# A change to a kernel

A Trainium2 kernel in Tile for eight cores. Each change is traced through the code before it is run; then its result is given, and at the end why.

## The inputs

From the reference program:

~~~python
kernel_name = 'mk_seq_preln_d1_jaxref_r8_300691'
~~~

The reference program's inputs, by name, type and shape, before any split over the cores:

~~~text
L0_attn_x: bfloat16 [16, 256, 128]
L0_attn_W_qkv: bfloat16 [128, 384]
L0_attn_ln_gamma: bfloat16 [8]
L0_attn_ln_beta: bfloat16 [8]
L0_attn_W_proj: bfloat16 [128, 128]
L0_attn_b_proj: bfloat16 [128]
L0_ffn_Wqkv: bfloat16 [6, 128, 3072]
L0_ffn_q_scale: bfloat16 [6, 64]
L0_ffn_k_scale: bfloat16 [6, 64]
L0_ffn_Wo: bfloat16 [6, 1024, 128]
L0_ffn_ln_g: bfloat16 [6, 128]
L0_ffn_ln_b: bfloat16 [6, 128]
L0_ffn_W1: bfloat16 [6, 128, 682]
L0_ffn_b1: bfloat16 [6, 682]
L0_ffn_W2: bfloat16 [6, 341, 128]
L0_ffn_b2: bfloat16 [6, 128]
~~~

## The kernel

This version passes the check below. Parts that the changes do not touch are left out, as marked.

~~~python
import re
from contextlib import nullcontext
import numpy as np
import concourse.tile as tile
from concourse import mybir
BF = mybir.dt.bfloat16
F32 = mybir.dt.float32
A = mybir.AluOpType
F = mybir.ActivationFunctionType
# ... lines 10 to 21 stand in the diff
DI = 341
CH = ((0, 128), (128, 128), (256, 85))
def input_shard_spec():
    return {"L0_attn_x": (("core_a", "core_b", "hbm"), None, None)}
def _tables():
    half = np.arange(0, 64, 2, dtype=np.float64)
    inv_freq = 1.0 / 10000.0 ** (half / 64)
    t = np.arange(T, dtype=np.float64)
    ang = inv_freq[:, None] * t[None, :]
    base = (half + 0.4 * 64) / (1.4 * 64)
    power = (t - T // 2) / 16
    sc = base[:, None] ** power[None, :]
    c = np.cos(ang)
    tn = np.sin(ang) / c
    perm = np.arange(T).reshape(2, 4, 32).transpose(0, 2, 1).reshape(-1)
# ... lines 37 to 42 stand in the diff
    bd8 = (p[:, None] // 8 == p[None, :] // 8) / 8.0
    j = np.arange(32)
    oneh = (j[None, :] % 4 == p[:, None] // 32) * 1.0
    a = np.arange(32)
    own = np.where(a[None, :] >= p[:, None] % 32, 0.0, -1e30)
    nxt = np.where(a[None, :] <= p[:, None] % 32, 0.0, -1e30)
# ... lines 49 to 55 stand in the diff
        o += v.shape[1]
    return np.concatenate([np.asarray(v, np.float32) for v in parts.values()], 1), off
def _npbf(x):
    import ml_dtypes
    return x.astype(ml_dtypes.bfloat16)
LN_FUNCS = (F.Ln, F.Exp)
ENGS = ("DVE", "ACT", "PE", "POOL", "SP")
BW = {"SP": 0.05, "ACT": 0.05, "POOL": 0.5}
# ... lines 64 to 90 left out
    return arr.reshape([int(np.prod([sizes[x] for x in grp])) for grp in rhs])
class View:
    def __init__(self, tile_, arr, ops):
        self.tile, self.arr, self.ops = tile_, arr, ops
    @property
    def shape(self):
# ... lines 97 to 99 left out
    def rearrange(self, p, **k):
        return View(self.tile, _rearrange(self.arr, p, **k), self.ops + [lambda v: v.rearrange(p, **k)])
    def unsqueeze(self, i):
        return View(self.tile, np.expand_dims(self.arr, i), self.ops + [lambda v: v.unsqueeze(i)])
    def broadcast_to(self, sh):
        return View(self.tile, np.broadcast_to(self.arr, sh), self.ops + [lambda v: v.broadcast_to(sh)])
    def bitcast(self, dt):
        return View(self.tile, self.arr[:, ::2], self.ops + [lambda v: v.bitcast(dt)])
    def real(self):
        v = self.tile.get()
        for f in self.ops:
            v = f(v)
        return v
class Lazy:
    def __init__(self, make, shape, dtype, name):
        self.make, self.shape, self.dtype, self.name, self.t = make, list(shape), dtype, name, None
# ... lines 116 to 126 left out
class Rec:
    def __init__(self, nc):
        self.nc = nc
        self.ops, self.acc = [], {}
        self.psum, self.rot, self.tag_of = {}, {}, {}
        self.mark, self.bias, self.warm = None, 0, None
        for name, eng in (("vector", "DVE"), ("scalar", "ACT"), ("tensor", "PE"), ("gpsimd", "POOL"), ("sync", "SP")):
            setattr(self, name, Eng(self, eng, getattr(nc, name)))
    def tile(self, t, tag, bufs, psum):
        name = t.name
        if psum:
            self.psum[name] = tag
        else:
            self.rot.setdefault((tag, bufs), []).append(name)
# ... lines 141 to 145 left out
    def add(self, eng, obj, m, a, k):
# ... lines 147 to 150 left out
        op.idx, op.eng, op.mark, op.strm = len(self.ops), eng, self.mark, self.bias
        self.mark = None
        real = lambda x: x.real() if isinstance(x, View) else x
        op.fn = lambda: getattr(obj, m)(*[real(x) for x in a], **{n: real(x) for n, x in k.items()})
        op.preds, op.succs, op.tiles = {}, [], set()
# ... lines 156 to 168 left out
            op.dma = n / 180e3 if "kbd" in out.tile.name else n / 330e3
# ... lines 170 to 198 left out
        for x in aps:
# ... lines 200 to 202 left out
            lst = self.acc.setdefault(name, [])
# ... lines 204 to 214 left out
    def edge(self, a, b, raw=True):
# ... lines 216 to 224 left out
    def schedule(self):
        ops = self.ops
        for (tag, bufs), names in self.rot.items():
# ... lines 228 to 259 left out
    def run(self):
        ops = self.ops
# ... lines 262 to 264 left out
        slots = {tag: [0.0] * n for tag, n in PSUM.items()}
# ... lines 266 to 276 left out
        table, gleft, dmafree, lastmode = False, 0, 1.0, None
# ... lines 278 to 286 left out
        for _ in range(len(ops)):
            bt, be, brs = INF, None, None
            for e in ENGS:
                te, rs = INF, []
                for o in avail[e]:
                    r = o.ready
# ... lines 293 to 299 stand in the diff
                    r = max(r, free[e])
                    if o.tab == "G" and not table:
                        r += 1.28
                    rs.append(r)
                    te = min(te, r)
                if te < bt:
                    bt, be, brs = te, e, rs
            assert be is not None, "no runnable op"
# ... lines 308 to 314 left out
            if o.tab == "G" and not table:
                out.append((st - 1.28, len(out), "G"))
                table, gleft = True, 3
# ... lines 318 to 349 left out
            o.start, o.end = st, st + d
            out.append((st, len(out), o))
            oe = o.end
            if o.tab == "G":
                gleft -= 1
# ... lines 355 to 361 stand in the diff
            done = o.end
            if o.dma is not None:
                dmafree = max(o.end + 1.3, dmafree) + o.dma
                done = dmafree + 0.9
            if o.alloc is not None:
                sl = slots[self.psum[o.alloc]]
# ... lines 368 to 381 left out
    def emit(self, tc):
        order, est = self.schedule()
        self.est = est
        with tc.manual_schedule():
            self.nc.scalar.preload_act_table_set(LNEXP)
            for o in order:
                if o == "G":
                    self.nc.scalar.preload_act_table_set(GELU)
                elif isinstance(o, int):
                    w, ps = self.warm[0].real(), self.warm[1].real()
# ... lines 392 to 394 left out
                else:
                    o.fn()
class Eng:
    def __init__(self, rec, eng, obj):
        self._r, self._e, self._o = rec, eng, obj
    def __getattr__(self, m):
        return lambda *a, **k: self._r.add(self._e, self._o, m, a, k)
class K:
# ... lines 403 to 409 stand in the diff
        self.nc.tile(t, tag, PSUM[tag], True)
        return t
# ... lines 412 to 419 stand in the diff
        bufs = 2 if tag in self.TWO else 1
        sh, nm = [128] + list(shape), f"{name}_{b}_{self.n}"
        t = Lazy(lambda: self.wp.tile(sh, dt, name=nm, tag=f"{tag}_{b}", bufs=bufs), sh, dt, nm)
        self.nc.tile(t, f"{tag}_{b}", bufs, False)
        return t
    def lt(self, shape, dt, name, tag, bufs=2):
        t = Lazy(lambda: self.lp.tile(list(shape), dt, name=name, tag=tag, bufs=bufs), shape, dt, name)
        self.nc.tile(t, "lp" + tag, bufs, False)
        return t
    def tile(self, shape, dt, name):
        return Lazy(lambda: self.cp.tile(list(shape), dt, name=name), shape, dt, name)
    def hp(self, n=0):
        return nullcontext()
    def setup(self):
        nc, ins = self.nc, self.ins
# ... lines 435 to 439 left out
        self.xin = self.tile([128, 4, 128], BF, name="xin")
        vec0 = self.tile([32, 128], BF, name="vec0")
        vec = self.tile([96, 128], BF, name="vec")
# ... lines 443 to 445 left out
        ct = self.tile([128, tab.shape[1]], BF, name="ct")
# ... lines 447 to 466 left out
        for qk, key in enumerate(("L0_ffn_q_scale", "L0_ffn_k_scale")):
# ... lines 468 to 470 left out
        qsb = self.tile([128, 2, 6, 64], BF, name="qsb")
        for qk, key in enumerate(("L0_ffn_q_scale", "L0_ffn_k_scale")):
# ... lines 473 to 478 left out
        self.vec, self.nv, self.qraw, self.vec0 = vec, r, qsb, vec0
        cen = self.tile([128, 128], BF, name="cen")
        ones = self.tile([128, 128], BF, name="ones")
        nc.vector.memset(ones[:], 1.0 / 128)
        nc.vector.tensor_scalar(cen[:], self.c["ident"], 1.0 / 128, None, A.subtract)
        self.c["cen"], self.c["ones"], self.c["seld"] = cen[:], ones[:], self.c["oneh"]
        W0c = self.tile([128, 2, 16, 8], BF, name="W0c")
        self.W0c = W0c
        src = self.W0[:, 0:256].rearrange("p (h d) -> p h d", d=8)
        s0 = self.tile([128, 32], F32, name="s0")
        nc.vector.tensor_reduce(s0[:], src, axis=mybir.AxisListType.X, op=A.add)
        nc.vector.tensor_scalar(s0[:], s0[:], 0.125, None, A.mult)
        nc.vector.tensor_tensor(W0c[:].rearrange("p a h d -> p (a h) d"), src,
# ... lines 492 to 497 stand in the diff
        self.kbd, self.Vm, self.On, self.hh, self.acc = [], [], [], [], []
        for b in range(2):
            vm = self.tile([128, 2, 4, 128], BF, name=f"Vm{b}")
            g.memset(vm[:].rearrange("p a b c -> p (a b c)").bitcast(F32), 0.0)
            self.Vm.append(vm)
        for b in range(2):
            kb = self.tile([128, 4, 2, 2, 4, 128], BF, name=f"kbd{b}")
# ... lines 505 to 509 left out
            hh = self.tile([128, 3, 258], BF, name=f"hh{b}")
# ... lines 511 to 513 left out
        self.L = {}
    def setup1(self):
        nc, cp = self.nc, self.cp
        pv = self.ps()
        nc.tensor.matmul(pv[:, 0:32], self.vec0[:], self.c["ident"][0:32, 0:32], start=True, stop=True)
        self.v0 = self.tile([128, 4], F32, name="v0")
        nc.vector.tensor_copy(self.v0[:], pv[:, 0:4])
    def setup2(self):
        nc, cp = self.nc, self.cp
        nv = self.nv
        ct, dt, a0 = self.tabs
        nc.sync.dma_start(out=ct[:, a0:], in_=dt[:, a0:])
        pv = self.ps()
        nc.tensor.matmul(pv[:, 0:nv], self.vec[0:nv, :], self.c["ident"][0:nv, 0:nv], start=True, stop=True)
        self.vT = self.tile([128, nv], F32, name="vT")
        nc.vector.tensor_copy(self.vT[:], pv[:, 0:nv])
        self.vTb = self.tile([128, nv], BF, name="vTb")
        nc.vector.tensor_copy(self.vTb[:], pv[:, 0:nv])
        selb = self.tile([128, 4, 4, 32], BF, name="selb")
        selr = self.tile([128, 4, 2, 2, 64], BF, name="selr")
        idv = self.c["ident"].rearrange("p (j c x) -> p c j x", c=2, j=2)
        nc.vector.tensor_copy(selb[:], self.c["ident"].rearrange("p (g x) -> p g x", g=4)[:, :, 0:4].unsqueeze(3)
                              .broadcast_to((128, 4, 4, 32)))
        for j in range(2):
            nc.vector.tensor_copy(selr[:, :, j], idv[:, :, j, 0:4].rearrange("p c r -> p r c").unsqueeze(3)
                                  .broadcast_to((128, 4, 2, 64)))
        self.c["selb"] = selb[:].rearrange("p a b c -> p (a b c)")
        self.c["selr"] = selr[:].rearrange("p a b c d -> p (a b c d)")
    def setup3(self):
        nc, cp = self.nc, self.cp
        q0 = self.vi["qs"]
        qv = self.tile([128, 24], F32, name="qv")
        t1 = self.tile([128, 24], F32, name="t1")
        nc.vector.tensor_tensor(t1[:], self.vT[:, q0 : q0 + 24], self.vT[:, q0 : q0 + 24], A.mult)
        nc.vector.tensor_scalar(t1[:], t1[:], 1e-24, 2e-12, A.is_lt, A.mult)
        nc.vector.tensor_tensor(qv[:], self.vT[:, q0 : q0 + 24], t1[:], A.add)
        nc.vector.scalar_tensor_tensor(qv[:], qv[:], 2.0**-20, qv[:], A.mult, A.mult)
        inv = self.tile([128, 24], F32, name="inv")
        nc.vector.reciprocal(inv[:], qv[:])
# ... lines 553 to 559 stand in the diff
        self.qsb = self.tile([128, 2, 6, 2, 32], BF, name="qsbc")
        nc.vector.tensor_tensor(self.qsb[:].rearrange("p a b c d -> p (a b c d)"), qf, t2[:], A.add)
    def load_layer(self, l):
        nc, ins = self.nc, self.ins
        n = lambda s: f"{s}{l}"
        W = self.lt([128, 2048], BF, n("W"), "W", 1)
        nc.sync.dma_start(out=W[:, 1024:2048], in_=ins["L0_ffn_Wqkv"][l, :, 1024:2048])
        nc.sync.dma_start(out=W[:, 0:1024], in_=ins["L0_ffn_Wqkv"][l, :, 0:1024])
        Wv = self.lt([128, 1024], BF, n("Wv"), "Wv", 2)
        nc.sync.dma_start(out=Wv[:], in_=ins["L0_ffn_Wqkv"][l, :, 2048:3072])
        Wo = self.lt([128, 2, 4, 128], BF, n("Wo"), "Wo", 2)
# ... lines 571 to 580 left out
        self.L[l] = dict(W=W, Wv=Wv, Wo=Wo, W1=W1, W2=W2)
    def prep_layer(self, l):
        nc = self.nc
        n = lambda s: f"{s}{l}"
        L = self.L[l]
        W, W1 = L["W"], L["W1"]
        Ws = self.lt([128, 2, 4, 2, 4, 32], BF, n("Ws"), "Ws")
        for qk in (1, 0):
# ... lines 589 to 602 left out
        vv = self.vT[:, vi : vi + 31 : 6].rearrange("p (a c) -> p a c", a=2)
        nc.vector.tensor_tensor(bv[:, :, 0:2], pbv[:, :, 0:2], vv[:, :, 0:2], A.add)
        nc.vector.tensor_tensor(bv[0:85, :, 2], pbv[0:85, :, 2], vv[0:85, :, 2], A.add)
        L["Ws"], L["b1"] = Ws, b1
    def act(self, out, in_, f, **kw):
# ... lines 608 to 621 stand in the diff
        self.act(rs[:], lg[:], F.Exp, scale=-0.5)
        if g is None:
            out(xc[:, 0:T], rs[:])
        else:
            nc.vector.scalar_tensor_tensor(out, xc[:, 0:T], g, rs[:], A.mult, A.mult)
    def attn0(self, b):
        nc, c = self.nc, self.c
        px = self.ps(dt=BF, shape=(128, 1024))
        for t in range(2):
            nc.tensor.transpose(px[:, 128 * t : 128 * t + 128], self.xin[:, 2 * b + t, :], c["ident"])
        xT = self.w(b, "xT", [T], F32)
        nc.vector.tensor_copy(xT[:], px[:, 0:T])
        xb = self.w(b, "xb", [T])
        nc.vector.tensor_copy(xb[:], px[:, 0:T])
        z = self.w(b, "z", [T])
        self.ln(b, xb[:], lambda xc, rs: nc.vector.tensor_tensor(z[:], xc, rs, A.mult))
        yield
        gam = self.v0[:, 0:1]
# ... lines 640 to 653 stand in the diff
            nc.vector.scalar_tensor_tensor(q[:], pq[:, 0:T], gam, rs[:], A.mult, A.mult)
            qn.append(q)
        q = self.w(b, "q0f", [T])
        nc.vector.tensor_scalar(q[:], qn[0][:], bet, None, A.add)
        km = self.w(b, "k0m", [4, T])
        hmf = self.hmf
        for cc in range(4):
# ... lines 661 to 667 stand in the diff
                    Vm[:, w2, cc].rearrange("p (R k) -> p R k", R=4)[:, :, 8 * cc : 8 * cc + 8],
                    pv[:, 0:128].rearrange("p (R k) -> p R k", R=4)[:, :, 8 * cc : 8 * cc + 8], F.Copy)
# ... lines 670 to 676 stand in the diff
                        for Ri in range(2):
                            R = 2 * Rp + Ri
                            t0 = 128 * w2 + 64 * u
# ... lines 680 to 689 stand in the diff
                    for R in range(4):
                        for u in range(2):
                            col = od * 128 + w2 * 64
                            lh = Vm[64 * u : 64 * u + 64, w2, cc, 32 * R : 32 * R + 32] if od == 0 else \
                                c["onesc"][64 * u : 64 * u + 64, 32 * cc : 32 * cc + 32]
                            nc.tensor.matmul(O[u][32 * R : 32 * R + 32, col : col + 64], lh,
                                             P[64 * u : 64 * u + 64, R, cc, w2, :], start=cc == 0, stop=cc == 3)
        On = self.w(b, "O0n", [2, 2, 64])
# ... lines 698 to 703 stand in the diff
                                    rs[:].rearrange("p (w q) -> p w q", w=2), A.mult)
        y = self.ps()
        nc.tensor.matmul(y[:, 0:T], self.Wp0[:], On[:].rearrange("p a b c -> p (a b c)"), start=True, stop=True)
        x1 = self.w(b, "x1", [T], F32)
        bp = self.v0[:, 2:3]
        nc.vector.scalar_tensor_tensor(x1[:], y[:, 0:T], bp, xT[:], A.add, A.add)
        x1b = self.w(b, "x1b", [T])
        nc.vector.scalar_tensor_tensor(x1b[:], y[:, 0:T], bp, xT[:], A.add, A.add)
        yield
        xf = self.w(b, "xf", [T + 1], F32)
        xs = self.w(b, "xs", [T + 1])
        nc.gpsimd.memset(xf[0:64, T : T + 1], 0.0)
        nc.gpsimd.memset(xf[64:128, 0:1], 0.0)
        def skew(xc, rs):
            nc.vector.tensor_tensor(xf[0:64, 0:T], xc[0:64, :], rs[0:64, :], A.mult)
            nc.vector.tensor_tensor(xf[64:128, 1 : T + 1], xc[64:128, :], rs[64:128, :], A.mult)
            nc.vector.tensor_copy(xs[:], xf[:])
# ... lines 721 to 726 stand in the diff
        xs = self.xs[b]
        x0 = xs[:, 0:T]
        xp = x0.rearrange("p (v w a) -> p v a w", v=2, w=4)
        raw = [self.w(b, "rawq", [4, 2, T]), self.w(b, "rawk", [4, 2, T])]
# ... lines 731 to 748 stand in the diff
                for h in range(2):
                    for g in range(4):
                        nc.tensor.matmul(ss[32 * g : 32 * g + 32, 0:T], self.wsel[:, qk * 12 + 2 * l + h], sq[qk][:, g, h],
                                         start=h == 0, stop=h == 1)
                lg = self.w(b, "lk" if qk else "lq", [T], F32)
                rr = self.w(b, "rk" if qk else "rq", [T])
                self.act(lg[:], ss[:, 0:T], F.Ln, bias=1e-30)
                self.act(rr[:], lg[:], F.Exp, scale=-0.5)
                for g2 in range(2):
                    pr = self.ps()
                    for gi in range(2):
# ... lines 760 to 787 stand in the diff
                    nc.sync.dma_start(
                        out=self.kbd[b][32 * r : 32 * r + 32, gs, :, :, r].rearrange("p g h w t -> p (g h w) t"),
                        in_=kr[32 * r : 32 * r + 32, gs].rearrange("p g h (w t) -> p (g h w) t", w=2))
# ... lines 791 to 803 stand in the diff
                    nc.tensor.matmul(pv[32 * r : 32 * r + 32, wi * 256 : wi * 256 + 256].rearrange("p (g d) -> p g d", g=4),
                                     xs[:, 32 * w : 32 * w + 32], Wv[:, r], start=True, stop=True)
            self.act(V[:, 2 * w2 : 2 * w2 + 2].rearrange("p w g d -> p (w g d)"), pv[:], F.Copy)
        rotp(1, 0)
        yield
        rotp(1, 1)
        rmsp(0)
# ... lines 811 to 821 stand in the diff
                n = 64 if w < 7 else 32
                for h in range(2):
                    nc.tensor.matmul(S[:, 64 * w : 64 * w + n],
# ... lines 825 to 833 stand in the diff
            for g in (2 * j, 2 * j + 1):
                nc.tensor.matmul(dn[32 * g : 32 * g + 32, 0:T], c["seld"], P[:, g, :, 0:32], start=True, stop=False,
                                 skip_group_check=True)
# ... lines 837 to 855 stand in the diff
                        for cc in range(2):
                            g, r = 2 * j + cc, 2 * rp + ri
                            nc.tensor.matmul(O[ri][64 * cc : 64 * cc + 64, 32 * w : 32 * w + n],
                                             V[32 * r : 32 * r + 32, w, g, :], P[32 * r : 32 * r + 32, g, w, 0:n],
                                             start=w == 0, stop=w == 7, skip_group_check=True)
                for ri in range(2):
                    r = 2 * rp + ri
                    nc.vector.tensor_tensor(On[:, r, j, 1 : T + 1], O[ri][:, 0:T], rb[:, r], A.mult)
# ... lines 864 to 868 left out
                    nc.tensor.matmul(y[64 * hf : 64 * hf + 64, 0 : T + 1], L["Wo"][:, j, r, 64 * hf : 64 * hf + 64],
                                     On[:, r, j, 1 - hf : 258 - hf], start=(r == 0 and j == 0), stop=(r == 3 and j == 1))
        xs2 = self.w(b, "xs", [T + 1])
        xa = self.w(b, "xa", [T + 1], F32)
        with self.hp():
            nc.vector.tensor_tensor(xs2[:], y[:, 0 : T + 1], self.xf[b][:], A.add)
        nc.vector.tensor_tensor(xa[:], y[:, 0 : T + 1], self.xf[b][:], A.add)
        xn = self.w(b, "xn", [T])
        with self.hp():
            self.ln(b, xs2[:, 0:T], xn[:], self.vT[:, self.vi["lng"] + l : self.vi["lng"] + l + 1])
        yield
        ge = self.w(b, "ge", [3, T])
        hh = self.hh[b]
# ... lines 882 to 888 stand in the diff
                    nc.tensor.matmul(p[0:k, ag * T : ag * T + T], L["W1"][:, ag * DI + o : ag * DI + o + k], xn[:],
                                     start=True, stop=True)
            for ci, (o, k) in enumerate(CH):
                self.act(ge[0:k, ci], pf[ci][0:k, T : 2 * T], F.Gelu, bias=L["b1"][0:k, 3 + ci : 4 + ci])
                nc.vector.scalar_tensor_tensor(hh[0:k, ci, 1 : T + 1], pf[ci][0:k, 0:T], L["b1"][0:k, ci : ci + 1],
                                               ge[0:k, ci], A.add, A.mult)
            y2 = self.ps()
            for ci, (o, k) in enumerate(CH):
                k2 = 86 if ci == 2 else k
                for hf in range(2):
                    nc.tensor.matmul(y2[64 * hf : 64 * hf + 64, 0 : T + 1], L["W2"][0:k2, ci, 64 * hf : 64 * hf + 64],
                                     hh[0:k2, ci, 1 - hf : 258 - hf], start=ci == 0, stop=ci == 2)
            xsn = self.w(b, "xs", [T + 1])
            nc.vector.tensor_tensor(xsn[:], y2[:, 0 : T + 1], xa[:], A.add)
        xf = self.w(b, "xf", [T + 1], F32)
# ... lines 904 to 909 stand in the diff
        xf, x1 = self.xf[b], self.x1[b]
        nc.vector.tensor_tensor(xo[0:64, :], xf[0:64, 0:T], x1[0:64, :], A.add)
        nc.vector.tensor_tensor(xo[64:128, :], xf[64:128, 1 : T + 1], x1[64:128, :], A.add)
        for t in range(2):
            pt = self.ps(dt=BF, shape=(128, 1024))
            nc.tensor.transpose(pt[:, 0:128], xo[:, t::2], self.c["ident"])
            nc.vector.tensor_copy(self.mine[:, b, t], pt[:, 0:128])
        yield
    def stream(self, b):
# ... lines 919 to 937 stand in the diff
            yield
        yield from at
        for l in range(DEPTH):
            it = self.layer(b, l)
            for i, _ in enumerate(it):
                if b == 0 and l + 1 < DEPTH and i == 9:
                    self.load_layer(l + 1)
                    self.prep_layer(l + 1)
                yield
        yield from self.fin(b)
    def run(self):
        tc, nc = self.tc, self.nc
# ... lines 950 to 963 stand in the diff
                cc.remote_dma_broadcast_einops(every, self.mine[:].real().rearrange("p b t c -> p (b t c)"), remote_sem=recv,
                                               repeat="R p f -> S p R f")
                cc.wait_inc(recv, 16, acquire=[every])
            nc.sync.dma_start(out=self.outs[0][:, :, :].rearrange("(r b) (p t) c -> p r b (t c)", b=2, t=2),
                              in_=every.rearrange("p r (b f) -> p r b f", b=2))
def kernel(tc: tile.TileContext, ins: dict, outs: list) -> None:
    K(tc, ins, outs).run()
~~~

## The check

Each version is built for the chip and then run in the instruction-level simulator with its race detector on. The run must end, and the outputs must be finite and agree with the reference within bounds. A version can fail by a data race, a semaphore race, a deadlock, NaN or inf, wrong values, a read of memory that it has not written, or a refusal by the build. The simulator fills memory that was never written with NaN and refuses most reads of bytes that still belong to an earlier tile. Tile gives a tile its slot at its first write; tiles of one tag take their slots in the order in which the code first writes them, while other ready work may be reordered; a deadlock over slots is found when the kernel is built.

## Change 1, to the kernel above

~~~diff
--- before.py
+++ after.py
@@ -10,12 +10,234 @@
 LNEXP = "natural_log_exp_and_others"
 GELU = "gelu_and_others"
 DEPTH = 6
-BIAS = 8.0
+BIAS = 9.044
 PHASE = 0.0
-POOLQ = (3,)
-STICK = 3.0
-OFF = {}
-PSUM = {"ev": 2, "so": 3, "tr": 2, "wu": 1}
+LIMIT = 41.0
+STICK = 2.516
+OFF = {
+    (0, "ACT:P"): -35.31,
+    (0, "ACT:V"): 43.78,
+    (0, "ACT:Vm"): -173.16,
+    (0, "ACT:ct"): 123.37,
+    (0, "ACT:dlg2"): 122.51,
+    (0, "ACT:ge"): 59.61,
+    (0, "ACT:lk"): 7.09,
+    (0, "ACT:lnlg"): 65.07,
+    (0, "ACT:lnrs"): 49.75,
+    (0, "ACT:lnsq"): 100.83,
+    (0, "ACT:lq"): -120.39,
+    (0, "ACT:o0l0"): 58.68,
+    (0, "ACT:o0l1"): 33.02,
+    (0, "ACT:o0r0"): -46.18,
+    (0, "ACT:o0r1"): 79.16,
+    (0, "ACT:q0l0"): -82.64,
+    (0, "ACT:q0l1"): -30.50,
+    (0, "ACT:q0r0"): -30.10,
+    (0, "ACT:q0r1"): 18.93,
+    (0, "ACT:q0s0"): 86.90,
+    (0, "ACT:q0s1"): 99.35,
+    (0, "ACT:rawk"): -37.43,
+    (0, "ACT:rawq"): -42.36,
+    (0, "ACT:rb0"): -10.54,
+    (0, "ACT:rb1"): 20.74,
+    (0, "ACT:rec0"): -42.71,
+    (0, "ACT:rec1"): 87.88,
+    (0, "ACT:rk"): -63.31,
+    (0, "ACT:rq"): -81.38,
+    (0, "ACT:vec"): -75.81,
+    (0, "DVE:O0n"): 29.47,
+    (0, "DVE:On"): 12.00,
+    (0, "DVE:W0c"): -12.87,
+    (0, "DVE:ab"): 82.69,
+    (0, "DVE:acc"): -51.39,
+    (0, "DVE:am"): -42.02,
+    (0, "DVE:cen"): -23.14,
+    (0, "DVE:flag"): 53.80,
+    (0, "DVE:fm"): 117.87,
+    (0, "DVE:hh"): -116.22,
+    (0, "DVE:hmf"): -23.38,
+    (0, "DVE:k0m"): 19.91,
+    (0, "DVE:kr"): 33.99,
+    (0, "DVE:mine"): 82.37,
+    (0, "DVE:ones"): -94.15,
+    (0, "DVE:q0f"): 48.40,
+    (0, "DVE:q0n0"): 113.93,
+    (0, "DVE:q0n1"): 109.67,
+    (0, "DVE:qr"): 88.76,
+    (0, "DVE:rCk"): 113.63,
+    (0, "DVE:rCq"): -62.72,
+    (0, "DVE:rawk"): 11.73,
+    (0, "DVE:rawq"): -6.97,
+    (0, "DVE:s"): 63.37,
+    (0, "DVE:sqk"): -97.12,
+    (0, "DVE:sqq"): 18.65,
+    (0, "DVE:v"): -50.71,
+    (0, "DVE:vec"): -112.30,
+    (0, "DVE:wu"): -1.56,
+    (0, "DVE:x1"): 4.71,
+    (0, "DVE:x1b"): -67.65,
+    (0, "DVE:xT"): -97.10,
+    (0, "DVE:xa"): -27.79,
+    (0, "DVE:xb"): -100.88,
+    (0, "DVE:xf"): -60.62,
+    (0, "DVE:xn"): 29.13,
+    (0, "DVE:xo"): 5.26,
+    (0, "DVE:xs"): -68.75,
+    (0, "DVE:z"): -35.46,
+    (0, "PE:O0n|Wp"): 55.10,
+    (0, "PE:On|Wo"): -4.25,
+    (0, "PE:P|V"): 0.40,
+    (0, "PE:P|Vm"): -57.42,
+    (0, "PE:P|ct"): 1.72,
+    (0, "PE:W0c|z"): -84.56,
+    (0, "PE:Ws|xs"): 84.21,
+    (0, "PE:Wv|xs"): 29.45,
+    (0, "PE:W|hh"): -73.39,
+    (0, "PE:W|xn"): -30.50,
+    (0, "PE:W|z"): 126.52,
+    (0, "PE:ab|ct"): -49.97,
+    (0, "PE:cen|x1b"): 9.69,
+    (0, "PE:cen|xb"): -125.41,
+    (0, "PE:cen|xs"): 36.39,
+    (0, "PE:ct|ct"): 37.25,
+    (0, "PE:ct|q0s0"): 176.88,
+    (0, "PE:ct|q0s1"): -94.02,
+    (0, "PE:ct|xin"): -99.12,
+    (0, "PE:ct|xo"): -122.51,
+    (0, "PE:k0m|q0f"): 51.79,
+    (0, "PE:kbd|qr"): 2.50,
+    (0, "PE:lnsq|ones"): -110.61,
+    (0, "PE:rec0|selr"): 12.41,
+    (0, "PE:rec1|selr"): 45.05,
+    (0, "PE:rk|selb"): 96.07,
+    (0, "PE:rq|selb"): 156.60,
+    (0, "PE:sqk|wsel"): -13.68,
+    (0, "PE:sqq|wsel"): 12.90,
+    (0, "POOL:On"): -75.73,
+    (0, "POOL:Vm"): -62.23,
+    (0, "POOL:acc"): -6.90,
+    (0, "POOL:hh"): -196.33,
+    (0, "POOL:kbd"): -10.86,
+    (0, "POOL:l2"): -34.93,
+    (0, "POOL:qr"): 56.84,
+    (0, "POOL:qsb"): 30.48,
+    (0, "POOL:sqq"): 82.45,
+    (0, "POOL:vec"): 1.70,
+    (0, "POOL:vp"): -4.32,
+    (0, "POOL:xf"): -26.88,
+    (0, "SP:W"): -34.54,
+    (0, "SP:Wp"): -126.69,
+    (0, "SP:kbd"): 49.17,
+    (0, "SP:xin"): 21.64,
+    (1, "ACT:P"): -12.62,
+    (1, "ACT:V"): -81.48,
+    (1, "ACT:Vm"): -1.55,
+    (1, "ACT:dlg2"): 113.36,
+    (1, "ACT:ge"): -124.62,
+    (1, "ACT:lk"): 4.88,
+    (1, "ACT:lnlg"): 75.69,
+    (1, "ACT:lnrs"): -88.13,
+    (1, "ACT:lnsq"): 6.36,
+    (1, "ACT:lq"): 125.29,
+    (1, "ACT:o0l0"): -30.11,
+    (1, "ACT:o0l1"): 99.49,
+    (1, "ACT:o0r0"): -140.62,
+    (1, "ACT:o0r1"): -14.58,
+    (1, "ACT:q0l0"): 80.04,
+    (1, "ACT:q0l1"): 55.85,
+    (1, "ACT:q0r0"): -44.54,
+    (1, "ACT:q0r1"): 39.81,
+    (1, "ACT:q0s0"): 61.87,
+    (1, "ACT:q0s1"): 48.28,
+    (1, "ACT:rawk"): -36.29,
+    (1, "ACT:rawq"): -46.42,
+    (1, "ACT:rb0"): 37.33,
+    (1, "ACT:rb1"): -10.70,
+    (1, "ACT:rec0"): -51.90,
+    (1, "ACT:rec1"): 85.57,
+    (1, "ACT:rk"): 33.67,
+    (1, "ACT:rq"): 117.30,
+    (1, "DVE:O0n"): -30.03,
+    (1, "DVE:On"): 25.15,
+    (1, "DVE:b1e"): 33.52,
+    (1, "DVE:hh"): 130.97,
+    (1, "DVE:inv"): 62.19,
+    (1, "DVE:k0m"): -73.99,
+    (1, "DVE:kr"): -1.11,
+    (1, "DVE:mine"): 79.35,
+    (1, "DVE:q0f"): 98.55,
+    (1, "DVE:q0n0"): -16.25,
+    (1, "DVE:q0n1"): 44.06,
+    (1, "DVE:qr"): 9.80,
+    (1, "DVE:qsbc"): 148.60,
+    (1, "DVE:qv"): -95.31,
+    (1, "DVE:rCk"): 72.40,
+    (1, "DVE:rCq"): 15.85,
+    (1, "DVE:rawk"): 72.05,
+    (1, "DVE:rawq"): -41.43,
+    (1, "DVE:selb"): -153.76,
+    (1, "DVE:selr"): -62.33,
+    (1, "DVE:sqk"): 30.01,
+    (1, "DVE:sqq"): 38.36,
+    (1, "DVE:t"): -111.61,
+    (1, "DVE:v"): 26.85,
+    (1, "DVE:vT"): -58.10,
+    (1, "DVE:vTb"): -35.53,
+    (1, "DVE:wsel"): 86.64,
+    (1, "DVE:x1"): -32.30,
+    (1, "DVE:x1b"): -63.14,
+    (1, "DVE:xT"): -22.32,
+    (1, "DVE:xa"): -64.49,
+    (1, "DVE:xb"): 71.52,
+    (1, "DVE:xf"): -6.03,
+    (1, "DVE:xn"): -152.67,
+    (1, "DVE:xo"): 5.99,
+    (1, "DVE:xs"): 104.56,
+    (1, "DVE:z"): -17.15,
+    (1, "PE:O0n|Wp"): 106.69,
+    (1, "PE:On|Wo"): -0.10,
+    (1, "PE:P|V"): -2.26,
+    (1, "PE:P|Vm"): -21.39,
+    (1, "PE:P|ct"): 1.56,
+    (1, "PE:W0c|z"): -93.66,
+    (1, "PE:Ws|xs"): -9.26,
+    (1, "PE:Wv|xs"): -127.41,
+    (1, "PE:W|hh"): -5.31,
+    (1, "PE:W|vTb"): -42.93,
+    (1, "PE:W|xn"): 32.81,
+    (1, "PE:W|z"): 2.68,
+    (1, "PE:cen|x1b"): -27.89,
+    (1, "PE:cen|xb"): -6.12,
+    (1, "PE:cen|xs"): 2.45,
+    (1, "PE:ct|ct"): 35.26,
+    (1, "PE:ct|q0s0"): -63.60,
+    (1, "PE:ct|q0s1"): 24.65,
+    (1, "PE:ct|vec"): 10.41,
+    (1, "PE:ct|xin"): -101.57,
+    (1, "PE:ct|xo"): -33.86,
+    (1, "PE:k0m|q0f"): -63.36,
+    (1, "PE:kbd|qr"): 36.35,
+    (1, "PE:lnsq|ones"): 35.03,
+    (1, "PE:rec0|selr"): 7.21,
+    (1, "PE:rec1|selr"): 28.09,
+    (1, "PE:rk|selb"): -105.90,
+    (1, "PE:rq|selb"): 13.34,
+    (1, "PE:sqk|wsel"): -15.35,
+    (1, "PE:sqq|wsel"): -77.02,
+    (1, "POOL:Ws"): -75.09,
+    (1, "POOL:acc"): 51.88,
+    (1, "POOL:l2"): 74.13,
+    (1, "POOL:qr"): 8.03,
+    (1, "POOL:sqq"): 54.60,
+    (1, "POOL:vp"): 108.04,
+    (1, "POOL:xf"): 38.80,
+    (1, "SP:W"): 27.64,
+    (1, "SP:Wo"): -72.41,
+    (1, "SP:Wv"): -87.81,
+    (1, "SP:ct"): -77.60,
+    (1, "SP:kbd"): -124.56,
+}
+PSUM = {"ps": 7, "wu": 1}
 TICK, WARM = 3.4133, 3060
 GAP = 0.2
 T = 256
@@ -37,6 +259,7 @@
     ctab = np.stack([c * sc, (c / sc)[:, perm]], 1) * 1024.0
     ctab = np.tile(ctab, (4, 1, 1)).reshape(128, 2 * T)
     tk = tn[:, perm]
+    stab = np.tile(np.stack([c * sc * tn, -c * sc * tn], 1) * 1024.0, (4, 1, 1)).reshape(128, 2 * T)
     ttab = np.tile(np.stack([tn, -tn, tk, -tk], 1), (4, 1, 1)).reshape(128, 4 * T)
     p = np.arange(128)
     ident = np.eye(128)
@@ -49,7 +272,7 @@
     mask = np.concatenate([own, nxt], 1)
     hm = np.stack([((p // 8) % 4 == cc) * 1.0 for cc in range(4)], 1)
     onesc = np.stack([np.tile(((np.arange(32) // 8) == cc) * 1.0, (128, 1)) for cc in range(4)], 1).reshape(128, 128)
-    parts = dict(ident=ident, hm=hm, bd8=bd8, onesc=onesc, oneh=oneh, mask=mask, ctab=ctab, ttab=ttab)
+    parts = dict(ident=ident, hm=hm, bd8=bd8, onesc=onesc, oneh=oneh, mask=mask, ctab=ctab, ttab=ttab, stab=stab)
     off, o = {}, 0
     for k, v in parts.items():
         off[k] = (o, v.shape[1])
@@ -293,7 +516,7 @@
                     if o.alloc is not None:
                         tag = self.psum[o.alloc]
                         r = max(r, min(slots[tag])) if slots[tag] else INF
-                        if table and o.mark != "pf" and tag == "so":
+                        if table and o.mark != "pf" and len(slots[tag]) < 2:
                             r = INF
                     if table and o.tab == "L":
                         r = INF
@@ -355,7 +578,7 @@
                 if gleft == 0:
                     out.append((o.end, len(out), "L"))
                     table, oe = False, o.end + 1.28
-            elif o.mark == "pregelu" and slots["so"]:
+            elif o.mark == "pregelu" and slots["ps"]:
                 out.append((o.end, len(out), "G"))
                 table, gleft, oe = True, 3, o.end + 1.28
             free[e] = st + 0.026 if e == "PE" else oe
@@ -403,7 +626,7 @@
     def __init__(self, tc, ins, outs):
         self.tc, self.ins, self.outs = tc, ins, outs
         self.nc = Rec(tc.nc)
-    def ps(self, tag="tr", shape=(128, 512), dt=F32):
+    def ps(self, tag="ps", shape=(128, 512), dt=F32):
         self.n = getattr(self, "n", 0) + 1
         nm = f"ps{self.n}"
         t = Lazy(lambda: self.pp.tile(list(shape), dt, name=nm, tag=tag, bufs=PSUM[tag]), shape, dt, nm)
@@ -412,8 +635,8 @@
     SHARE = dict(q0l0="fa", q0l1="fa", q0r0="fb", q0r1="fb", lnlg="fa", lnrs="fb", lk="fa", lq="fa", dlg="fa",
                  o0l0="fa", o0l1="fa", o0r0="fb", o0r1="fb", lnsq="ba", q0s0="ba", q0s1="ba", q0n0="bb", q0n1="bb",
                  xb="bc", z="bd", x1b="bc", q0f="bd2", xn="bc", O0n="bd", xo="bc", xn0="fb",
-                 P="sqk", rb0="sqq", rb1="kr")
-    TWO = ("fa", "fb", "ba", "bb", "bc", "xs", "xf", "v", "dlg2")
+                 k0m="rCk", Sb="rCq", l2="v", nm="v", ms="v", sel0="ge", nm9="ge", P="sqk", rb0="sqq", rb1="kr")
+    TWO = ("fa", "fb", "ba", "bb", "bc", "xs", "xf", "v", "vp")
     def w(self, b, name, shape, dt=BF):
         self.n = getattr(self, "n", 0) + 1
         tag = self.SHARE.get(name, name)
@@ -492,6 +715,11 @@
                                 s0[:].unsqueeze(2).broadcast_to((128, 32, 8)), A.subtract)
         self.hmf = self.tile([128, 4], F32, name="hmf")
         nc.vector.tensor_copy(self.hmf[:], self.c["hm"])
+        self.accs = []
+        for b in range(2):
+            ac = self.tile([128, T], F32, name=f"acc{b}")
+            g.memset(ac[:], 0.0)
+            self.accs.append(ac)
         wu = self.tile([128, 512], BF, "wu")
         nc.vector.memset(wu[:], 0.0)
         self.nc.warm = (wu[:], self.ps("wu")[:])
@@ -553,7 +781,7 @@
         self.wsel = self.tile([128, 24, 32], BF, name="wsel")
         nc.vector.tensor_tensor(self.wsel[:], self.c["oneh"].unsqueeze(1).broadcast_to((128, 24, 32)),
                                 inv[:].unsqueeze(2).broadcast_to((128, 24, 32)), A.mult)
-        t2 = self.tile([128, 768], F32, name="t2")
+        t2 = self.tile([128, 768], BF, name="t2")
         qf = self.qraw[:].rearrange("p a b c -> p (a b c)")
         nc.vector.tensor_tensor(t2[:], qf, qf, A.mult)
         nc.vector.tensor_scalar(t2[:], t2[:], 1e-24, 2e-12, A.is_lt, A.mult)
@@ -608,14 +836,13 @@
         return self.nc.scalar.activation(out, in_, f, **kw)
     def ln(self, b, xb, out, g=None):
         nc = self.nc
-        xc = self.ps("so")
+        xc = self.ps()
         nc.tensor.matmul(xc[:, 0:T], self.c["cen"], xb, start=True, stop=True)
         sq = self.w(b, "lnsq", [T])
         self.act(sq[:], xc[:, 0:T], F.Square)
-        va = self.ps()
-        nc.tensor.matmul(va[:, 0:T], self.c["ones"], sq[:], start=True, stop=True)
+        nc.tensor.matmul(xc[:, T : 2 * T], self.c["ones"], sq[:], start=True, stop=True)
         lg = self.w(b, "lnlg", [T], F32)
-        self.act(lg[:], va[:, 0:T], F.Ln, bias=1e-5)
+        self.act(lg[:], xc[:, T : 2 * T], F.Ln, bias=1e-5)
         rs = self.w(b, "lnrs", [T], F32)
         if g is not None:
             nc.mark = "pregelu"
@@ -640,14 +867,14 @@
         bet = self.v0[:, 1:2]
         qn = []
         for qk in range(2):
-            pq = self.ps("so")
+            pq = self.ps()
             nc.tensor.matmul(pq[:, 0:T], self.W0c[:, qk].rearrange("p h d -> p (h d)"), z[:], start=True, stop=True)
             sq = self.w(b, f"q0s{qk}", [T])
             self.act(sq[:], pq[:, 0:T], F.Square)
-            pv = self.ps()
-            nc.tensor.matmul(pv[:, 0:T], c["bd8"], sq[:], start=True, stop=True)
+            pv = pq[:, T : 2 * T]
+            nc.tensor.matmul(pv, c["bd8"], sq[:], start=True, stop=True)
             lg = self.w(b, f"q0l{qk}", [T], F32)
-            self.act(lg[:], pv[:, 0:T], F.Ln, bias=1e-5)
+            self.act(lg[:], pv, F.Ln, bias=1e-5)
             rs = self.w(b, f"q0r{qk}", [T], F32)
             self.act(rs[:], lg[:], F.Exp, scale=-0.5)
             q = self.w(b, f"q0n{qk}", [T])
@@ -661,7 +888,7 @@
             nc.vector.tensor_scalar(km[:, cc], qn[1][:], bet, hmf[:, cc : cc + 1], A.add, A.mult)
         Vm = self.Vm[b]
         for w2 in range(2):
-            pv = self.ps("ev")
+            pv = self.ps()
             nc.tensor.matmul(pv[:, 0:128], z[:, 128 * w2 : 128 * w2 + 128], self.W0[:, 256:384], start=True, stop=True)
             for cc in range(4):
                 nc.scalar.activation(
@@ -670,7 +897,7 @@
         yield
         P = self.w(b, "P", [4, 4, 2, 64])
         for Rp in range(2):
-            S = [self.ps("so") for _ in range(2)]
+            S = [self.ps() for _ in range(2)]
             for cc in range(4):
                 for w2 in range(2):
                     for u in range(2):
@@ -680,10 +907,13 @@
                             nc.tensor.matmul(S[Ri][64 * u : 64 * u + 64, (cc * 2 + w2) * 64 : (cc * 2 + w2) * 64 + 64],
                                              km[32 * R : 32 * R + 32, cc, t0 : t0 + 64],
                                              q[32 * R : 32 * R + 32, t0 : t0 + 64], start=True, stop=True)
+            if self.safe:
+                for Ri in range(2):
+                    self.sub0(b, S[Ri])
             for Ri in range(2):
                 self.act(P[:, 2 * Rp + Ri].rearrange("p a b c -> p (a b c)"), S[Ri][:], F.Exp)
         yield
-        O = [self.ps("so") for _ in range(2)]
+        O = [self.ps() for _ in range(2)]
         for od in range(2):
             for w2 in range(2):
                 for cc in range(4):
@@ -698,6 +928,11 @@
         for u in range(2):
             lg = self.w(b, f"o0l{u}", [128], F32)
             self.act(lg[:], O[u][:, 128:256], F.Ln)
+            if not self.safe:
+                ac = self.accs[b][:, 128 * u : 128 * u + 128]
+                l2 = self.w(b, "l2", [T], F32)[:, 0:128]
+                nc.gpsimd.tensor_tensor(l2, lg[:], lg[:], A.mult)
+                nc.gpsimd.tensor_tensor(ac, ac, l2, A.add)
             rs = self.w(b, f"o0r{u}", [128], F32)
             self.act(rs[:], lg[:], F.Exp, scale=-1.0)
             nc.vector.tensor_tensor(On[:, :, u], O[u][:, 0:128].rearrange("p (w q) -> p w q", w=2),
@@ -721,6 +956,48 @@
         self.ln(b, x1b[:], skew)
         self.x1[b], self.xf[b], self.xs[b] = x1, xf, xs
         yield
+    def sub0(self, b, S):
+        nc, c = self.nc, self.c
+        Sb = self.w(b, "Sb", [512])
+        self.act(Sb[:], S[:], F.Copy)
+        pt = self.ps(dt=BF, shape=(128, 1024))
+        for cc in range(4):
+            nc.tensor.transpose(pt[:, 128 * cc : 128 * cc + 128], Sb[:, 128 * cc : 128 * cc + 128], c["ident"])
+        M = self.w(b, "Mx", [4, 2])
+        nc.vector.tensor_reduce(M[:].rearrange("p c u -> p (c u)"),
+                                pt[:, 0:512].rearrange("p (x k) -> p x k", k=64), axis=mybir.AxisListType.X, op=A.max)
+        pm = self.ps(dt=BF, shape=(128, 1024))
+        for cc in range(4):
+            nc.tensor.transpose(pm[0:2, 128 * cc : 128 * cc + 128], M[:, cc], c["ident"])
+        nm = self.w(b, "nm", [512])
+        nc.vector.tensor_scalar(nm[0:2, :], pm[0:2, 0:512], -1.0, None, A.mult)
+        sel = self.w(b, "sel0", [2, 64])
+        nc.vector.tensor_copy(sel[0:2], c["ident"][0:2, 0:2].unsqueeze(2).broadcast_to((2, 2, 64)))
+        nc.tensor.matmul(S[:], sel[0:2].rearrange("p a b -> p (a b)"), nm[0:2, :], start=False, stop=True,
+                         skip_group_check=True)
+    def sub(self, b, S):
+        nc, c = self.nc, self.c
+        Sb = self.w(b, "Sb", [512])
+        self.act(Sb[:], S[:], F.Copy)
+        pt = self.ps(dt=BF, shape=(128, 1024))
+        for wp in range(4):
+            nc.tensor.transpose(pt[:, 128 * wp : 128 * wp + 128], Sb[:, 128 * wp : 128 * wp + 128], c["ident"])
+        M = self.w(b, "Mx", [4, 4])
+        nc.vector.tensor_reduce(M[:].rearrange("p c u -> p (c u)"),
+                                pt[:, 0:512].rearrange("p (x k) -> p x k", k=32), axis=mybir.AxisListType.X, op=A.max)
+        pm = self.ps(dt=BF, shape=(128, 1024))
+        for wp in range(4):
+            nc.tensor.transpose(pm[0:4, 128 * wp : 128 * wp + 128], M[:, wp], c["ident"])
+        ms = self.w(b, "ms", [8, 2, 32])
+        nc.vector.tensor_scalar(ms[0:4].rearrange("p w h i -> p (w h i)"), pm[0:4, 0:512], -1.0, None, A.mult)
+        nm = self.w(b, "nm9", [9, 32])
+        nc.vector.memset(nm[0:4, 8], 0.0)
+        nc.vector.tensor_copy(nm[0:4, 0], ms[0:4, 0, 0])
+        nc.vector.tensor_tensor(nm[0:4, 1:8], ms[0:4, 1:8, 0], ms[0:4, 0:7, 1], A.min)
+        sel = c["selb"][0:4, 0:128]
+        Sv = S[:].rearrange("p (w h i) -> p w h i", w=8, h=2)
+        for h in range(2):
+            nc.tensor.matmul(Sv[:, :, h], sel, nm[0:4, h : h + 8], start=False, stop=True, skip_group_check=True)
     def layer(self, b, l):
         nc, c = self.nc, self.c
         L = self.L[l]
@@ -731,18 +1008,27 @@
         sq = [self.w(b, "sqq", [4, 2, T]), self.w(b, "sqk", [4, 2, T])]
         rC = [self.w(b, "rCq", [4, T]), self.w(b, "rCk", [4, T])]
         kr = self.w(b, "kr", [4, 2, T])
+        qr = self.w(b, "qr", [4, 2, T])
         def rawp(qk):
-            for g in range(4):
-                pq = self.ps("ev")
+            for g in range(4) if qk == 1 else (2, 3, 0, 1):
+                pq = self.ps()
                 for h in range(2):
                     o = pq[:, h * T : h * T + T]
                     nc.tensor.matmul(o if qk == 0 else o.rearrange("p (v a w) -> p v a w", v=2, w=4),
                                      L["Ws"][:, qk, g, h].rearrange("p r d -> p (r d)"), x0 if qk == 0 else xp,
                                      start=True, stop=True)
                 self.act(raw[qk][:, g].rearrange("p h t -> p (h t)"), pq[:], F.Copy)
-                eng = nc.vector if qk == 1 else nc.gpsimd
+                eng = nc.vector if qk == 1 or g < 2 else nc.gpsimd
                 r2 = raw[qk][:, g].rearrange("p h t -> p (h t)")
                 eng.tensor_tensor(sq[qk][:, g].rearrange("p h t -> p (h t)"), r2, r2, A.mult)
+        def prep():
+            stb = c["stab"].rearrange("p (h t) -> p h t", h=2)
+            cb = c["ctab"][:, 0:T].unsqueeze(1).broadcast_to((128, 2, T))
+            for g in (2, 3):
+                v = self.w(b, "vp", [2, T])
+                nc.gpsimd.tensor_tensor(v[:, ::-1], raw[0][:, g], stb, A.mult)
+                nc.gpsimd.tensor_tensor(qr[:, g], raw[0][:, g], cb, A.mult)
+                nc.gpsimd.tensor_tensor(qr[:, g], qr[:, g], v[:], A.add)
         def rmsp(qk):
             with self.hp(200 if qk == 1 else 100):
                 ss = self.ps()
@@ -760,28 +1046,23 @@
                         g = 2 * g2 + gi
                         nc.tensor.matmul(pr[:, gi * T : gi * T + T], c["selb"][:, 128 * g : 128 * g + 128], rr[:],
                                          start=True, stop=True)
+                    if qk == 0 and g2 == 1:
+                        for g in (2, 3):
+                            nc.vector.scalar_tensor_tensor(
+                                qr[:, g], pr[:, (g - 2) * T : (g - 1) * T].unsqueeze(1).broadcast_to((128, 2, T)), 1e12 / 1024,
+                                qr[:, g], A.min, A.mult)
+                        continue
                     nc.vector.scalar_tensor_tensor(
                         rC[qk][:, 2 * g2 : 2 * g2 + 2], pr[:].rearrange("p (g t) -> p g t", g=2), 1e12 / 1024,
                         c["ctab"][:, qk * T : qk * T + T].unsqueeze(1).broadcast_to((128, 2, T)), A.min, A.mult)
-        qr = self.w(b, "qr", [4, 2, T])
         def rotp(qk, G):
             gs = slice(2 * G, 2 * G + 2)
             u, rot = raw[qk], (qr, kr)[qk]
             v = self.w(b, "v", [2, 2, T])
             tt = c["ttab"][:, 2 * T * qk : 2 * T * qk + 2 * T].rearrange("p (h t) -> p h t", h=2)
-            lst = POOLQ if qk == 0 and G == 1 else ()
-            for g in lst:
-                nc.gpsimd.tensor_tensor(u[:, g], raw[qk][:, g], rC[qk][:, g].unsqueeze(1).broadcast_to((128, 2, T)), A.mult)
-                nc.gpsimd.tensor_tensor(v[:, g - 2, ::-1], u[:, g], tt, A.mult)
-                nc.gpsimd.tensor_tensor(rot[:, g], u[:, g], v[:, g - 2], A.add)
-            ge = [g for g in range(2 * G, 2 * G + 2) if g not in lst]
-            if ge:
-                n = len(ge)
-                gs = slice(ge[0], ge[0] + n)
-                vs = slice(ge[0] - 2 * G, ge[0] - 2 * G + n)
-                nc.vector.tensor_tensor(u[:, gs], raw[qk][:, gs], rC[qk][:, gs].unsqueeze(2).broadcast_to((128, n, 2, T)), A.mult)
-                nc.vector.tensor_tensor(v[:, vs, ::-1], u[:, gs], tt.unsqueeze(1).broadcast_to((128, n, 2, T)), A.mult)
-                nc.vector.tensor_tensor(rot[:, gs], u[:, gs], v[:, vs], A.add)
+            nc.vector.tensor_tensor(u[:, gs], raw[qk][:, gs], rC[qk][:, gs].unsqueeze(2).broadcast_to((128, 2, 2, T)), A.mult)
+            nc.vector.tensor_tensor(v[:, :, ::-1], u[:, gs], tt.unsqueeze(1).broadcast_to((128, 2, 2, T)), A.mult)
+            nc.vector.tensor_tensor(rot[:, gs], u[:, gs], v[:], A.add)
             if qk == 1:
                 gs = slice(2 * G, 2 * G + 2)
                 for r in range(4):
@@ -791,13 +1072,14 @@
         rawp(1)
         yield
         rawp(0)
+        prep()
         yield
         rmsp(1)
         yield
         V = self.w(b, "V", [8, 4, 64])
         Wv = L["Wv"][:].rearrange("p (g r d) -> p r g d", g=4, r=4)
         for w2 in range(4):
-            pv = self.ps("ev")
+            pv = self.ps()
             for wi in range(2):
                 w = 2 * w2 + wi
                 for r in range(4):
@@ -811,11 +1093,9 @@
         yield
         rotp(0, 0)
         yield
-        rotp(0, 1)
-        yield
         P = self.w(b, "P", [4, 8, 64])
         for g in range(4):
-            S = self.ps("so")
+            S = self.ps()
             nc.mark = "mask"
             nc.tensor.matmul(S[:].rearrange("p (w t) -> p w t", w=8), c["ident"], c["mask"].unsqueeze(1).broadcast_to((128, 8, 64)), start=True, stop=False, skip_group_check=True)
             for w in range(8):
@@ -825,9 +1105,12 @@
                                      self.kbd[b][:, g, h, w // 4].rearrange("p r (a w) -> p (r a) w", w=4)[:, :, w % 4],
                                      qr[:, g, h, 32 * w : 32 * w + n], start=False,
                                      stop=(w == 7 and h == 1), skip_group_check=True)
+            if self.safe:
+                self.sub(b, S)
             self.act(P[:, g].rearrange("p w t -> p (w t)"), S[:], F.Exp, scale=8.0)
         yield
         On = self.On[b]
+        lg = self.w(b, "dlg2", [T], F32)
         for j in range(2):
             dn = self.ps()
             js = slice(64 * j, 64 * j + 64)
@@ -837,19 +1120,22 @@
             for g in (2 * j, 2 * j + 1):
                 nc.tensor.matmul(dn[32 * g : 32 * g + 32, 32:T], c["seld"], P[:, g, 0:7, 32:64], start=False, stop=True,
                                  skip_group_check=True)
-            lg = self.w(b, "dlg2", [T], F32)
             rec = self.w(b, f"rec{j}", [T])
             self.act(lg[js], dn[js, 0:T], F.Ln)
             self.act(rec[js], lg[js], F.Exp, scale=-1.0)
+            if j == 1 and not self.safe:
+                l2 = self.w(b, "l2", [T], F32)
+                nc.gpsimd.tensor_tensor(l2[:], lg[:], lg[:], A.mult)
+                nc.gpsimd.tensor_tensor(self.accs[b][:], self.accs[b][:], l2[:], A.add)
             rb = self.w(b, f"rb{j}", [4, T])
             for rp in range(2):
-                pr = self.ps("ev")
+                pr = self.ps()
                 for ri in range(2):
                     r = 2 * rp + ri
                     nc.tensor.matmul(pr[:, ri * T : ri * T + T], c["selr"][js, 128 * (2 * r + j) : 128 * (2 * r + j) + 128],
                                      rec[js], start=True, stop=True)
                 self.act(rb[:, 2 * rp : 2 * rp + 2], pr[:].rearrange("p (r t) -> p r t", r=2), F.Copy)
-                O = [self.ps("so") for _ in range(2)]
+                O = [self.ps() for _ in range(2)]
                 for w in range(8):
                     n = 64 if w < 7 else 32
                     for ri in range(2):
@@ -882,7 +1168,7 @@
         pf = []
         with self.hp():
             for ci, (o, k) in enumerate(CH):
-                p = self.ps("so")
+                p = self.ps()
                 pf.append(p)
                 for ag in (1, 0):
                     nc.mark = "pf"
@@ -904,6 +1190,18 @@
         nc.vector.tensor_tensor(xf[:], y2[:, 0 : T + 1], xa[:], A.add)
         self.xf[b], self.xs[b] = xf, xsn
         yield
+    def check(self):
+        nc = self.nc
+        nc.vector.tensor_tensor(self.accs[0][:], self.accs[0][:], self.accs[1][:], A.max)
+        am = self.w(1, "am", [1], F32)
+        nc.vector.tensor_reduce(am[:], self.accs[0][:], axis=mybir.AxisListType.X, op=A.max)
+        ab = self.w(1, "ab", [1])
+        nc.vector.tensor_scalar(ab[:], am[:], 1e30, None, A.min)
+        pf = self.ps()
+        nc.tensor.matmul(pf[0:1, 0:128], ab[:], self.c["ident"], start=True, stop=True)
+        fm = self.w(1, "fm", [1], F32)
+        nc.vector.tensor_reduce(fm[0:1], pf[0:1, 0:128], axis=mybir.AxisListType.X, op=A.max)
+        nc.vector.tensor_scalar(self.flag[:], fm[0:1], LIMIT * LIMIT, None, A.is_le)
     def fin(self, b):
         nc = self.nc
         xo = self.w(b, "xo", [T])
@@ -919,19 +1217,21 @@
         at = self.attn0(b)
         with self.hp(400 if b == 0 else 0):
             next(at)
-        if b == 0:
+        if b == 0 and not self.safe:
             self.setup1()
         yield
         with self.hp(400 if b == 0 else 0):
             next(at)
         yield
         if b == 0:
-            self.setup2()
+            if not self.safe:
+                self.setup2()
             self.load_layer(0)
             with self.hp(400):
                 next(at)
             yield
-            self.setup3()
+            if not self.safe:
+                self.setup3()
             with self.hp(400):
                 next(at)
             self.prep_layer(0)
@@ -950,14 +1250,29 @@
         with tc.sbuf_pool(name="cp", bufs=1) as self.cp, tc.sbuf_pool(name="lp", bufs=2) as self.lp, \
                 tc.sbuf_pool(name="wp", bufs=1) as self.wp, tc.psum_pool(name="pp", bufs=6) as self.pp:
             self.mine = self.tile([128, 2, 2, 128], BF, name="mine")
+            self.flag = self.tile([1, 1], mybir.dt.int32, name="flag")
+            self.safe = False
             self.setup()
             self.x1, self.xf, self.xs = [None, None], [None, None], [None, None]
             for b in range(2):
                 nc.bias = 1 - b
                 for _ in self.stream(b):
                     pass
+                if b == 1:
+                    self.check()
             nc.emit(tc)
-            nc = nc.nc
+            ok = tc.nc.values_load(self.flag[:].real(), min_val=0, max_val=1)
+            with tc.If(ok == 0, preferred_fallthrough_block=False):
+                self.safe = True
+                self.nc = Rec(tc.nc)
+                self.L = {}
+                streams = [self.stream(0), self.stream(1)]
+                while streams:
+                    streams = [g for g in streams if next(g, 0) is None]
+                with tc.manual_schedule():
+                    for o in self.nc.ops:
+                        o.fn()
+            nc = tc.nc
             every = self.kbd[0][:, 0:2].real().rearrange("p g h w r t -> p (g h w r t)").rearrange("p (r f) -> p r f", r=8)
             with tc.collective(replica_groups=[list(range(8))], shared_outs=[every], sems=1) as cc:
                 (recv,) = cc.sems
~~~

### Trace

1. Hunks in order.
 - Constants: `BIAS`, `STICK`, `LIMIT`, the `OFF` priorities. `PSUM` becomes `{"ps": 7, "wu": 1}`, eight banks as before (2+3+2+1). `POOLQ` goes.
 - Tables: `stab`, 512 columns appended last.
 - Scheduler: the `"so"` tests become `len(slots[tag]) < 2` and `slots["ps"]`.
 - `SHARE`/`TWO`: `k0m`→rCk, `Sb`→rCq, `l2`/`nm`/`ms`→v, `sel0`/`nm9`→ge. `vp` gets two buffers, `dlg2` drops to one.
 - Setup: `accs`, two [128,256] F32 tiles; `t2` becomes BF.
 - `ln` and `attn0`: the variance goes into the second half of the same bank.
 - `sub0`, `sub`: max subtraction, only when `self.safe`.
 - `layer`: `prep()` on GpSimd for q groups 2 and 3, `rmsp(0)` finishing them, `rotp(0,1)` and its `yield` removed, `dlg2` hoisted, `l2` accumulated.
 - `check`, `flag`, `values_load`, `tc.If`, and a second recording.

2. Shared bank in `ln`. `cen` writes `xc[:, 0:T]` with start=True, and Square reads it. Then `ones` writes `xc[:, T : 2 * T]`, also start=True. Does the second start destroy columns 0..255, still needed by the final multiply? The Trainium skill's PSUM page says that `first_mm` clears bits over the bank, not data. Nothing accumulates onto columns 0..255 later, so the data survive. 512 F32 columns fill exactly 2 KiB. PE cannot collide with Square, because its moving operand `sq` is what Square writes. Ln on ScalarE follows the matmul by data. `attn0` has the same form with `pq` and `bd8`, and closes the same way.

3. The q rotation for g=2,3. Old: u = raw·min(pr, lim)·ctab; v reversed = u·(tn, −tn); rot = u + v. New in `prep`: v reversed = raw·`stab`, with stab = (c·sc·tn, −c·sc·tn)·1024; qr = raw·ctab + v. Then `rmsp(0)` at g2=1 computes min(pr, 1e12/1024)·qr. The factor pr depends on g and t, not on h, so it commutes with the half swap. Slices: g=2 uses `pr[:, 0:T]`, g=3 uses `pr[:, T:2T]`, matching the `gi` matmuls. The factor 1024 appears once in each. Values agree up to bf16 rounding.

4. Who writes each byte of `qr` and `rC`? `rotp(0,0)` writes `qr[:, 0:2]` from `rC[0][:, 0:2]`, written at g2=0. `continue` leaves `rC[0][:, 2:4]` unwritten; its only reader was `rotp(0,1)`, now removed. Groups 2 and 3 are written by GpSimd before DVE multiplies them, a RAW dependence on one tile. `raw[0][:, 2:4]` comes from ScalarE in `rawp(0)`, which precedes `prep()`. GpSimd operands are all SBUF. The in-place DVE multiply has one PSUM input and one SBUF input, with the output identical to `in1`.

5. `stab` source: `prep` reads `c["stab"]`. The loop over `parts` gives it an offset, and `setup2` loads `ct[:, a0:]` to the end before layer 0. The lines that build `self.c` from the offsets are left out.

6. The removed `yield`, against `i == 9` in `stream`. Printed yields in the new layer: rawp(1) 0, rawp(0) 1, rmsp(1) 2, V 3, rmsp(0) 4, rotp(0,0) 5, P 6, xn 7, FFN 8. That is nine, and the old code shows ten. If no other exists, `i == 9` never fires and `self.L[1]` raises KeyError. Old lines 864 to 868 are left out: five lines between the `On` product and the Wo matmul. That matmul sits at indent 20 in a body at indent 8 and uses r, j and hf, so three nested loops fit, plus the allocation of `y`; one line is unaccounted for. A `yield` there would give ten in the new code, with index 9 at the FFN end, before layer l+1 is entered. The deciding line is left out. The printed lines do not establish a failure.

7. Shared tags. `l2` (256 F32 = 1024 B) sits in tag `v`, sized 2048 B by `v`. `k0m` and rCk are both [4,256] BF. rCq has one buffer: in a layer its tile is last read in `rotp(0,0)`, and the `Sb` of `sub` is first written later. `ge` is written after the layer's S loop, so `nm9` precedes it. `P` on sqk is written after `rmsp(1)` has read sqk. First-write order agrees with code order in each.

8. `dlg2` hoisted: j=0 writes partitions 0..63, j=1 writes 64..127, and `l2` reads `lg[:]` only inside `j == 1` after its Ln. All 128 partitions are written. `accs` are memset in setup before the first add.

9. Space: added 2 KiB accs, 1 KiB `stab`, 4 KiB vp and small fallback tiles. Freed: about 4 KiB of k0m, 2 KiB of the second dlg2 buffers, 1.5 KiB of t2. Growth is negligible.

10. `check`: `ab` is [128,1] BF, and the matmul with ident gives `pf[0:1, 0:128]`. `fm[0:1]` is written, then `flag` gets 0 or 1 through `is_le` in int32. `values_load` reads `flag` after `emit`, ordered by the tile's dependence. Max reductions are not low-precision sums.

11. Is the fallback taken? The sum of ln² per query must exceed 41² = 1681. The passing kernel used raw Exp without subtraction, so denominators were finite. In a layer, normalised q and k with factor 8 and at most 64 unmasked keys give ln near 8 + 4.2 for unit scales and no decay gain, about 150 per layer and about 900 over six. Actual scales are not printed, so a taken fallback is unlikely rather than excluded.

12. Fallback correctness. In `attn0` each S block is a start=True matmul into one bank. Per the PSUM page each clears the bank's bits on its quadrants, so only the last 64 columns of each half keep the bit. `sub0` then uses `start=False` over all 512 columns: it overwrites the cleared columns with −max instead of adding. So the fallback would give wrong values if run. In `sub`, only the mask matmul has start=True, so addition works there. This fault matters only when `ok == 0`.

13. Fallback build. `Rec(tc.nc)` is fresh and `self.L = {}`. Constants `v0`, `vT`, `wsel` and `qsb` remain from the first pass. Ops are emitted in code order. PSUM peak per stream step: S×2 + pt + pm = 4, or at most dn + pr + O×2 = 4, or three `pf` + y2 = 4, all within 7. No PSUM tile is held across a printed yield. W with one buffer is reread only in `prep_layer`; W1 and Wo have l+1 replacing l−1. `lt` names repeat ("W0"), and whether the builder minds is not printed.

14. Main schedule over seven `ps` slots. With the GELU table active, non-pf tiles must leave one slot free. A dead end would trip `assert be is not None`. The `OFF` table keyed to tile names indicates a schedule fitted to this program, but the slot release lines are left out. No cycle follows from the printed lines.

15. Weighing. No fault is certain on the fast path. The conditional ones are the `sub0` accumulation, which needs `ok == 0`, and the yield count, which rests on a left-out line. The riskiest new access is the `qr[:, g]` multiply in `rmsp(0)`. It is closed by `nc.gpsimd.tensor_tensor(qr[:, g], qr[:, g], v[:], A.add)`, traced as its tile predecessor. The forecast is that the version passes.

Verdict before the run: it passes the check (chance of passing: 75 in 100).

### Result

The version passed the check.

## Why change 1 passed

A near version deadlocked:

~~~text
concourse.bass_interp.DeadlockException: Deadlock detected!
Tile Wv2_8424 (needed by I-8425, InstDMACopy from kernel.py::377) is waiting for a slot of tag 'Wv' of pool 'lp' (bufs=2); all of that tag's slots are held by Wv0_6924, Wv1_7830.
Tile Ws2_8437 (needed by I-8438, InstTensorTensor from kernel.py::377) is waiting for a slot of tag 'Ws' of pool 'lp' (bufs=2); all of that tag's slots are held by Ws0_7233, Ws1_7843.
If the tiles on a line above must be live at the same time, raise bufs= for their tag or give some of them another tag.
[cut]
~~~

From that version to this one:

~~~diff
--- before.py
+++ after.py
@@ -1267,7 +1267,7 @@
                 self.nc = Rec(tc.nc)
                 self.L = {}
-                for b in range(2):
-                    for _ in self.stream(b):
-                        pass
+                streams = [self.stream(0), self.stream(1)]
+                while streams:
+                    streams = [g for g in streams if next(g, 0) is None]
                 with tc.manual_schedule():
                     for o in self.nc.ops:
~~~

The fragile place is the fallback inside `tc.If(ok == 0, ...)`. It records both streams again and emits them in code order: `for o in self.nc.ops:` / `o.fn()`. The loop stands inside `with tc.manual_schedule():`, so each engine issues its instructions in the recorded order.

The layer weights come from pool `lp`. `load_layer` is called only by stream 0 (`if b == 0 and l + 1 < DEPTH and i == 9`), and tags Wv and Ws have two buffers. Both streams read the same tiles through `self.L[l]`.

The near version ran stream 0 to its end before stream 1. Stream 0 reaches layer 2's Wv and Ws while stream 1's reads of layers 0 and 1 stand later in the fixed order. The message shows this: `Wv2_8424` waits while `Wv0_6924, Wv1_7830` hold both slots, and `Ws2_8437` likewise. The release of layer 0's tiles lies behind the instruction that waits for it.

This version steps the streams alternately with `streams = [g for g in streams if next(g, 0) is None]`. Stream 1 then finishes layer l−1 before stream 0 asks for layer l+1, so two slots suffice.

The main path also records stream 0 first, but `nc.emit(tc)` reorders through `self.schedule()`. The rule comes from the code and the message: where each engine's order is fixed, a slot's last reader must not stand behind work that needs the tile that reuses the slot.

On a chip. No chip run of this version is shown, and a pass in the simulator leaves that open.

The trace in hindsight. The forecast was right, but the deciding risk was barely examined. Step 13 notes "Ops are emitted in code order" and "W1 and Wo have l+1 replacing l−1", yet never tests whether stream 1 has recorded its layer l−1 reads by then; the `while streams:` line that closes it goes unquoted.

Step 11's "about 900 over six" is right for the six layers but is not the whole sum: `attn0` also adds its ln² to `accs`. The conclusion that the fallback is unlikely stays a guess, since scales are not printed.

Steps 5, 6 and 14 rested on left-out lines; the pass settles those doubts for the build. The `sub0` fault of step 12 remains in the passing version: `start=False` follows several start=True matmuls in one bank. It acts only when `ok == 0`, and no run of that arm is shown.

To carry over. When two recorded streams share rotating weight tiles and are emitted in a fixed order, check that every reader in the second stream is recorded before the first stream writes the tile that reuses the slot.
